# A change to a kernel

A Trainium2 kernel in raw Bass. Each change is traced through the code before it is run; then its result is given, and at the end why.

## The inputs

The reference program's inputs, by name, type and shape:

~~~text
x: float32 [3125, 256]
src: int32 [53125]
dst: int32 [53125]
edge_weight: float32 [53125]
L0_gnn_W0: float32 [128, 256]
L0_gnn_b0: float32 [128]
L0_gnn_W1: float32 [128, 128]
L0_gnn_b1: float32 [128]
L0_mix_wq: float32 [256, 256]
L0_mix_wk: float32 [256, 256]
L0_mix_wv: float32 [256, 256]
L0_mix_wo: float32 [256, 256]
L0_mix_bo: float32 [256]
L0_mix_ln_k_g: float32 [64]
L0_mix_ln_k_b: float32 [64]
L0_mix_ln_v_g: float32 [64]
L0_mix_ln_v_b: float32 [64]
L0_ffn_gate_w: float32 [256, 8]
L0_ffn_gate_b: float32 [8]
L0_ffn_w1: float32 [8, 256, 1024]
L0_ffn_b1: float32 [8, 1024]
L0_ffn_w2: float32 [8, 1024, 256]
L0_ffn_b2: float32 [8, 256]
~~~

## The kernel

This version passes the check below. Parts that the changes do not touch are left out, as marked.

~~~python
from contextlib import ExitStack, contextmanager
import concourse.bass as bass
from concourse import mybir
from concourse.alu_op_type import AluOpType as ALU
F32 = mybir.dt.float32
BF16 = mybir.dt.bfloat16
F16 = mybir.dt.float16
I32 = mybir.dt.int32
ACT = mybir.ActivationFunctionType
AX_X = mybir.AxisListType.X
ds = bass.ds
N = 3125
E = 53125
D = 256
H = 128
P = 128
# ... lines 17 to 22 stand in the diff
NOWHERE = 1 << 20
F = 1024
NH = 8
HD = 64
FMAX = 3.4028234663852886e38
LAST = N - (NT - 1) * P
NP = NT * P
NR = NT + 1
EXTRA = NT
SPARE = 23
NG = NT * NR
# ... lines 34 to 37 left out
WIN = P * WC
SW = NR * WC
# ... lines 40 to 46 left out
XG = ((0, 7), (7, 13), (13, 19), (19, 25))
LG = ((0, 7), (7, 25))
STRIPS = [list(range(4 * k, 4 * k + 4)) for k in range(5)] + [[20, 21, 22], [23, 24]]
NS = len(STRIPS)
# ... lines 51 to 53 left out
ENDW = P + LAST
ENDN = 14
# ... lines 56 to 90 left out
KV_LAG = 5
# ... lines 92 to 96 left out
HELD = 16
# ... lines 98 to 102 left out
def graph_program(nc, a, out):
    ctx = ExitStack()
    with ctx:
# ... lines 106 to 114 left out
        XX = sb("XX", [P, NT, ROW])
        XN, X1 = XX[:, :, 0:D], XX[:, :, D:2 * D]
# ... lines 117 to 119 left out
        RY = sb("RY", [P, 6450])
        RING = sb("RING", [P, 5, 2560])
        W = sb("W", [P, 4096])
# ... lines 123 to 138 left out
        wq_n = hb[:, 5376:5888].rearrange("p (r n) -> p r n", r=2)
        woT = hb[:, 5888:6400].rearrange("p (r n) -> p r n", r=2)
        recs = RY[:, 0:1625].bitcast(BF16).rearrange("p (f n) -> p f n", f=5)
        lead_w = RY[:, 1626:2276]
        S0 = RY[:, 0:NT * H].rearrange("p (t n) -> p t n", n=H)
        Y = RY[:, 3250:6450].rearrange("p (t n) -> p t n", n=H)
        ohk = [RY[:, 3250 + 1152 * i:4402 + 1152 * i].bitcast(BF16) for i in range(2)]
        V = W[:, 0:2340].bitcast(BF16).rearrange("p (b n) -> p b n", b=2)
        khat = [W[:, 2340 + 516 * i:2856 + 516 * i].rearrange("p (g n) -> p g n", n=P + 1) for i in range(2)]
# ... lines 148 to 155 left out
        vacc = RY[:, 6066:6322]
        t1s = W[:, 2340:2852].rearrange("p (c n) -> p c n", c=2)
        kvp = W[:, 2852:3108].rearrange("p (c n) -> p c n", c=2)
        hTs = [W[:, 1024 * i:1024 * i + 1024].rearrange("p (c n) -> p c n", c=2) for i in range(2)]
        ebuf = [W[:, 512 * i:512 * i + 512].rearrange("p (t n) -> p t n", n=H) for i in range(2)]
        zts = [W[:, 2048 + 512 * i:2560 + 512 * i] for i in range(2)]
# ... lines 162 to 164 left out
        wo_n = ring[:, 1024:1536].rearrange("p (r n) -> p r n", r=2)
        W0_n = ring[:, 1536:1792]
        W1_n = ring[:, 1792:1920]
        b1_n = ring[0:NE, 1920:2944]
# ... lines 169 to 177 left out
        own_src = [h[:, 2048:2176] for h in hot_b]
        own_val = [h[:, 2176:2560].rearrange("p (a k) -> p a k", a=3) for h in hot_b]
        slot_of = [2, 3, 4, 0, 1]
# ... lines 181 to 188 left out
        e_tile = ring[:, NP:2 * NP]
        e_int = ring[:, 2 * NP:3 * NP].bitcast(I32)
        e_chunk = ring[:, 3 * NP:3 * NP + 2560]
# ... lines 192 to 205 left out
        iota_n = sb("iota_n", [P, P])
# ... lines 207 to 214 left out
        before = sb("before", [P, P], BF16)
# ... lines 216 to 228 left out
        cols = sb("cols", [P, 3])
# ... lines 230 to 259 left out
        ps = ctx.enter_context(nc.psum_tensor("ps", [P, 8, 512], F32))
        BUILD = (0, 1)
        ACC = 3
# ... lines 263 to 268 left out
        TURN = (2, 7)
        HELD_AT = ((MIXB, 0), (MIXB, D), (KVACC, 0), (KVACC, D), (PROD, 0), (PROD, D), (ACC, 0), (ACC, D), (ACC + 1, 0))
        def mix_out(m):
            bank, at = HELD_AT[max(m - HELD, 0)]
# ... lines 273 to 279 left out
        s_x = [sem(f"s_xg{g}") for g in range(len(XG))]
# ... lines 281 to 308 left out
        s_hot = sem("s_hot")
# ... lines 310 to 314 left out
        s_hevA = sem("s_hevA")
        s_hevD = sem("s_hevD")
        s_hnt = sem("s_hnt")
        s_hrd = sem("s_hrd")
# ... lines 319 to 327 left out
        s_wt5 = sem("s_wt5")
# ... lines 329 to 341 left out
        s_vsum = sem("s_vsum")
# ... lines 343 to 351 left out
        s_zc = sem("s_zc")
        s_zev = [sem(f"s_zev{l}") for l in (0, 1)]
# ... lines 354 to 392 left out
        m_store = sem("m_store")
        m_kept = sem("m_kept")
        m_chunk = sem("m_chunk")
        m_app = sem("m_app")
        m_hev = sem("m_hev")
        m_hnt = sem("m_hnt")
# ... lines 399 to 404 stand in the diff
            with eng.If(count > 1):
                with eng.Fori(1, count) as k:
                    yield k
        block = ctx.enter_context(nc.Block())
        @block.sync
        def _(sp):
            flat = lambda name: a[name].rearrange("(p t) -> p t", t=ET)
            half = lambda name: a[name].rearrange("(r p) n -> p r n", p=P)
# ... lines 413 to 415 left out
            def window(g, j):
                first = sp.value_load(base_i[0:1, ds(j, 1)], min_val=0, max_val=E - WIN)
                for to, name in ((src_w, "src"), (dst_w, "dst"), (val_w, "edge_weight")):
                    sp.dma_start(to[:, ds(j * WC, WC)], a[name][ds(first, WIN)].rearrange("(p c) -> p c", c=WC)).then_inc(s_win[g], 16)
            for g, (t0, t1) in enumerate(GROUPS):
                if g < 2:
                    for j in range(t0, t1):
                        window(g, j)
# ... lines 424 to 433 stand in the diff
                            (cols[:, 0:1], col("L0_gnn_b0")),
                            (cols[0:HD, 1:2], col("L0_mix_ln_k_g")), (cols[HD:P, 1:2], col("L0_mix_ln_k_g")),
                            (cols[0:HD, 2:3], col("L0_mix_ln_k_b")), (cols[HD:P, 2:3], col("L0_mix_ln_k_b"))):
                        sp.dma_start(to, src).then_inc(s_w, 16)
                for x in {0: (1, 2, 3)}.get(g, ()):
                    t0, last = XG[x][0], min(XG[x][1], NT - 1)
# ... lines 440 to 446 stand in the diff
                for to, piece in ((xbuf_dram, blank[:, 0:D]), (rbuf_dram, blank[:, D:ROW])):
                    w = D if to is xbuf_dram else RES
                    sp.dma_start(to[i * XS:(i + 1) * XS, :].rearrange("(p c) d -> p c d", p=P), piece.unsqueeze(1).to_broadcast([P, XS // P, w])).then_inc(s_xz, 16)
            sp.wait_ge(s_rounds, 1)
            with more_rounds(sp):
# ... lines 452 to 458 left out
                sp.dma_start(e_src, flat("src")).then_inc(m_load, 16)
                sp.dma_start(e_val, flat("edge_weight")).then_inc(m_load, 16)
                wide = adj_dram[0:30].rearrange("(k c) p n -> k c p n", c=5)
# ... lines 462 to 475 stand in the diff
                        put(c, jj, False)
                for c in range(2, 5):
                    for jj in range(5):
                        put(c, jj, True)
                with sp.Fori(0, 6) as k:
                    for c in range(5):
                        sp.wait_ge(m_app, k * 5 + c + 1)
                        sp.dma_start(e_chunk, adj_dram[ds(k * 5 + c, 1), :, :].rearrange("a p n -> p (a n)")).then_inc(m_chunk, 16)
                sp.wait_ge(m_app, 31)
                sp.dma_start(e_chunk[:, 0:chunk_width(30)], adj_dram[30, :, 0:chunk_width(30)]).then_inc(m_chunk, 16)
                sp.wait_ge(m_app, 32)
                sp.dma_start(e_chunk[:, 0:chunk_width(31)], adj_dram[31, :, 0:chunk_width(31)]).then_inc(m_chunk, 16)
                sp.wait_ge(m_app, 33)
                sp.wait_ge(m_hrd, NT + 1)
            def weights(e, s):
                for q in range(4):
                    sp.dma_start(w1s[s][32 * q:32 * q + 32, :, :], a["L0_ffn_w1"][ds(e, 1), q * HD:(q + 1) * HD, :].rearrange("a (c i) f -> i (a c) f", i=32)).then_inc(s_wl[s], 16)
                sp.dma_start(w2s[s], a["L0_ffn_w2"][ds(e, 1), :, :].rearrange("a (c p) f -> p (a c) f", p=P)).then_inc(s_wl[s], 16)
# ... lines 494 to 497 left out
            def kept_rows(e, s):
                sp.dma_start(rbs[:, s, :, :], rbuf_dram[ds(e * XS, XS), :].rearrange("(c p) f -> p c f", p=P)).then_inc(s_res[s], 16)
            def before(t0, t1):
                last = min(t1, NT - 1)
                sp.dma_start(out[t0 * P:last * P, :].rearrange("(t p) d -> p t d", p=P), X1[:, t0:last, :]).then_inc(s_pre, 16)
                if t1 == NT:
                    sp.dma_start(out[last * P:N, :], X1[0:LAST, last, :]).then_inc(s_pre, 16)
            for l in (0, 1):
                for q in range(NC):
# ... lines 507 to 520 left out
                    sp.dma_start(RING[:, slot_of[g % 5], 0:w], adj_dram[q, :, 0:w]).then_inc(s_ald[g % 5], 16)
                    if g == NC + 5:
                        sp.wait_ge(s_sum[0], 4)
                        sp.dma_start(HB[:, 0:16, 0:H], a["L0_ffn_gate_w"].rearrange("f e -> (f e)").partition_broadcast(P).rearrange("p (t r) -> p t r", t=16)).then_inc(s_gwb, 16)
# ... lines 525 to 547 left out
        def _(gp):
            gp.iota(ints[:, 0:NT], pattern=[[P, NT]], base=0, channel_multiplier=0).then_inc(s_const, 1)
            gp.memset(ones_f[:, :], 1.0).then_inc(s_const, 1)
            gp.memset(X1[:, NT - 1, :], 0.0).then_inc(s_zero, 1)
# ... lines 552 to 557 left out
            gp.iota(ints[:, 900:900 + SW], pattern=[[0, NR], [1, WC]], base=0, channel_multiplier=0).then_inc(s_const, 1)
# ... lines 559 to 572 left out
            for i in range(2):
                gp.memset(khat[i][:, 2:4, P:P + 1], 1.0).then_inc(s_fill, 1)
            gp.memset(vacc, 0.0).then_inc(s_fill, 1)
            gp.wait_ge(s_fill, 4)
            for it in range(NT + KV_LAG + 1):
                if 1 <= it <= NT:
                    j = it - 1
                    w1, w2, w3 = (recs[:, f, j * NR:(j + 1) * NR] for f in (2, 3, 4))
                    whole = lead_w[:, j * NR:(j + 1) * NR]
                    gp.wait_ge(s_recrd, j + 1)
                    gp.tensor_tensor(whole, w1, w2, ALU.add).then_inc(s_wpart, 1)
                    gp.wait_ge(s_wpart, j + 1)
                    gp.tensor_tensor(whole, whole, w3, ALU.add).then_inc(s_wsum, 1)
                if it > KV_LAG:
# ... lines 587 to 593 stand in the diff
            gp.memset(blank[:, ROW - 1:ROW].bitcast(I32), NOWHERE).then_inc(s_zero, 1)
            gp.wait_ge(s_w, 16 * NWL)
            gp.wait_ge(s_stats, NT)
            for j in range(NT):
                gp.wait_ge(s_xn, j + 1)
                gp.wait_ge(s_bmm, 37 + 4 * j)
                gp.tensor_tensor(X1[:, j, :], X1[:, j, :], bo_b[:, :], ALU.add).then_inc(s_bo, 1)
# ... lines 601 to 627 left out
            for e in range(NE):
                for c in range(4):
                    n = min(P, CAPX - c * P)
                    gp.wait_ge(s_row, 4 * e + c + 1)
                    gp.indirect_dma_start(out[:, :], bass.IndirectOffsetOnAxis(ap=rbs[0:n, e % 2, c, D + 1:RES].bitcast(I32), axis=0),
                                          ybs[0:n, e % 2, c, :], None, bounds_check=N - 1, oob_is_err=False).then_inc(s_out[e % 2], 16)
        @block.scalar
        def _(act):
            half = lambda name: a[name].rearrange("(r p) n -> p r n", p=P)
            act.wait_ge(s_const, 2)
            nc.scalar.activation(rsum[:, 0, 0:1], ones_f[:, 0:1], ACT.Sqrt)
            act.dma_start(X1[:, 0:XG[0][1], :], a["x"][0:XG[0][1] * P, :].rearrange("(j p) d -> p j d", p=P)).then_inc(s_x[0], 16)
            act.dma_start(wk_n, half("L0_mix_wk")).then_inc(s_kvw, 16)
            act.dma_start(wv_n, half("L0_mix_wv")).then_inc(s_kvw, 16)
            act.wait_ge(s_const, 11)
            nc.scalar.copy(before[:, :], before_f).then_inc(s_constb, 1)
            nc.scalar.copy(ident_b[:, :], ident[:, :]).then_inc(s_constb, 1)
            nc.scalar.activation(own_b[:, :], ident[:, :], ACT.Copy, scale=OWN).then_inc(s_constb, 1)
            nc.scalar.copy(upto_b[:, :], upto[:, :]).then_inc(s_constb, 1)
            def others_out():
                act.wait_ge(s_wt, 2)
                for to, bank in ((woT, ps[:, 3, :].rearrange("p (r n) -> p r n", r=2)), (W0T[:, :, :], ps[:, 4, 0:2 * P].rearrange("p (r n) -> p r n", r=2)),
                                 (W1T[:, :], ps[:, 4, 2 * P:3 * P]), (b1T[:, :, :], ps[:, 4, 3 * P:3 * P + 64].rearrange("p (f e) -> p f e", e=NE))):
                    nc.scalar.copy(to, bank).then_inc(s_wtc, 1)
# ... lines 652 to 655 left out
            def normal(j):
                act.wait_ge(s_rstd, 1 if j < LG[0][1] else 2)
                nc.scalar.activation(XN[:, j, :], X1[:, j, :], ACT.Identity, bias=lnb[:, j:j + 1], scale=lnr[:, j:j + 1]).then_inc(s_xn, 1)
            def cast(g):
# ... lines 660 to 663 left out
                nc.scalar.copy(srcf[:, m], src_w[:, n]).then_inc(s_cast, 1)
                nc.scalar.copy(dstf[:, m], dst_w[:, n]).then_inc(s_cast, 1)
                nc.scalar.copy(pay[:, t0 * C2:t1 * C2, 2, :], val_w[:, n].rearrange("p (c i) -> p c i", i=2)).then_inc(s_cast, 1)
            def turned(j):
                act.wait_ge(s_turned, j + 1)
                nc.scalar.copy(XT[:, :, j * P:(j + 1) * P], ps[:, MISC, D:2 * D].rearrange("p (c n) -> p c n", c=2)).then_inc(s_xt, 1)
# ... lines 670 to 679 left out
            def paired(j):
# ... lines 681 to 683 left out
                nc.scalar.copy(ohp[b].rearrange("p (c s i) -> p s c i", s=NR, i=2), ohs[b].rearrange("p (s c i) -> p s c i", c=C2, i=2)).then_inc(s_ohp, 1)
            def kept(j):
                act.wait_ge(s_slotted, j + 1)
                nc.scalar.copy(recs[:, :, j * NR:(j + 1) * NR], ps[:, MISC, 0:5 * NR].rearrange("p (f s) -> p f s", f=5)).then_inc(s_recrd, 1)
            def weigh(u):
                act.wait_ge(s_hot, u + 1)
                act.wait_ge(s_wsum, u + 1)
                blocks = list(enumerate(UNITS[u])) + [(4, (j, SPARE)) for j, s in UNITS[u] if j == s]
                for i, (j, s) in blocks:
                    last = nc.scalar.activation(hot[u % 4][:, 0, i, :], hot[u % 4][:, 0, i, :], ACT.Copy, scale=lead_w[:, j * NR + s:j * NR + s + 1])
                last.then_inc(s_wgt, 1)
            def evac(u):
                n, at = chunk_of(u), place_of(u)
# ... lines 697 to 701 left out
                nc.scalar.copy(RING[:, n % 2, at:at + w], ps[:, u % 2, 0:w]).then_inc(s_bev, 1)
                if u == last_unit(n):
                    act.wait_ge(s_bev, u + 1)
                    w = chunk_width(n)
                    act.dma_start(adj_dram[n, :, 0:w], RING[:, n % 2, 0:w]).then_inc(s_ast[n % 2], 16)
            def strip_out(k):
# ... lines 708 to 714 stand in the diff
                nc.scalar.copy(wkvT[:, c, :], ps[:, 4 + c, :]).then_inc(s_wtc, 1)
            for j in range(3):
                normal(j)
            starts = [t0 for t0, _ in GROUPS]
# ... lines 719 to 724 stand in the diff
                if it + 1 in starts:
                    cast(starts.index(it + 1))
                if it + 3 < NT:
# ... lines 728 to 731 left out
                    nc.scalar.activation(hrs[:, g % 2, :], hvar[:, g % 2, :], ACT.Sqrt).then_inc(s_hroot, 1)
                if it < NT:
                    paired(it)
# ... lines 735 to 746 stand in the diff
            def zout(l, k):
                w = width((STRIPS, Z1)[l][k])
# ... lines 749 to 755 stand in the diff
                act.wait_ge(s_nm[l], k + 1)
                ge(act, s_sm[0] if l == 0 else s_sum[1], k - 1)
                for i in range(len((STRIPS, Z1)[l][k])):
                    src = ps[:, TURN[k % 2], i * P:(i + 1) * P] if l == 0 else ebuf[k % 2][:, i, :]
                    last = nc.scalar.activation(ebuf[k % 2][:, i, :], src, ACT.Exp, bias=nmx[:, k % 2, i:i + 1], accum_out=rsum[:, k % 2, i:i + 1])
                last.then_inc(s_ex[l], 1)
            def tanh(l, k):
                w = len((STRIPS, Z1)[l][k])
# ... lines 764 to 812 left out
            def hidden(e):
                for f in range(8):
# ... lines 815 to 817 left out
                    nc.scalar.activation(hmT[:, f, 0:CAPX], ps[:, 2 + f % 3, 0:CAPX], ACT.Relu, bias=b1T[:, f, e:e + 1]).then_inc(s_hidv, 1)
# ... lines 819 to 824 left out
        def _(dve):
# ... lines 826 to 912 left out
            def slot(j):
# ... lines 914 to 923 left out
                v.tensor_tensor(V[:, b, :].rearrange("p (c f s i) -> p c f s i", f=5, s=NR, i=2),
                                ohp[b].rearrange("p (c s i) -> p c s i", s=NR, i=2).unsqueeze(2).to_broadcast([P, C2, 5, NR, 2]),
                                pay[:, j * C2:(j + 1) * C2, :, :].unsqueeze(3).to_broadcast([P, C2, 5, NR, 2]),
# ... lines 927 to 939 left out
            def normed(m):
                ge(dve, s_kvt, m - 1)
                ge(dve, s_vsum, m - 1)
# ... lines 943 to 948 stand in the diff
                n, (j, s) = len(b), b[0]
                own = [t for t, g in b if t == g]
# ... lines 951 to 956 stand in the diff
                            v.tensor_scalar(h[:, a, 4, :], iota_n[:, :], recs[:, a, i:i + 1], None, ALU.is_equal)
                    v.tensor_tensor(h[:, :, 0:n, :], iota_n[:, :].unsqueeze(1).unsqueeze(1).to_broadcast([P, 2, n, P]),
                                    recs[:, 0:2, j * NR + s:j * NR + s + n].unsqueeze(3).to_broadcast([P, 2, n, P]), ALU.is_equal).then_inc(s_hot, 1)
                    return
                if u == LEAD:
                    dve.wait_ge(s_recrd, NT)
                heads = [j * NR + s, j * NR + s + 2] if u < NT * (NS - 1) else [t * NR + place_in(s) for t in range(j, j + n // 2)]
# ... lines 964 to 974 stand in the diff
                for h, fields, every in views:
                    last = v.tensor_tensor(h[:, 1:4], h[:, 3:4].to_broadcast([P, 3, P, fields.shape[-1]]), wide(fields[:, 2:5], 3), ALU.mult)
                last.then_inc(s_hot, 1)
            def strip_out(k):
# ... lines 979 to 985 stand in the diff
                v.tensor_copy(Y[:, t, :], ps[:, HNB, D:D + H]).then_inc(s_hrd, 1)
            def mixed(m):
                dve.wait_ge(s_mixp, mixes_to_bank(m))
                dve.wait_ge(s_bo, m + 1)
                v.tensor_tensor(X1[:, m, :], X1[:, m, :], mix_out(m), ALU.add).then_inc(s_mrd, 1)
            heads = lambda x: x.rearrange("p (h d) -> p h d", d=HD)
            g_v = gvb[:, 0, :].unsqueeze(1).to_broadcast([P, 2, HD])
            b_v = gvb[:, 1, :].unsqueeze(1).to_broadcast([P, 2, HD])
            kv_t, kv_u = heads(sq[:, 0:P]), heads(sq[:, P:2 * P])
            def kv_scaled(c):
# ... lines 996 to 1002 left out
                link(v.tensor_scalar(k2, k2, cols[:, 1:2], None, ALU.mult))
            def kv_summed(c):
                k2 = heads(kvp[:, c, :])
                link(v.tensor_tensor(kv_t, heads(ps[:, PROD, c * P:(c + 1) * P]), g_v, ALU.mult))
                link(v.tensor_scalar(kv_u, b_v, float(N), None, ALU.mult))
                link(v.tensor_tensor(kv_t, kv_t, kv_u, ALU.add))
                link(v.tensor_scalar(kv_t, kv_t, cols[:, 2:3], None, ALU.mult))
                link(v.tensor_tensor(k2, k2, kv_t, ALU.add))
                link(v.tensor_scalar(k2, k2, 1.0 / N, None, ALU.mult))
# ... lines 1012 to 1018 stand in the diff
                dve.wait_ge(s_stats, LG[g][1])
                variance(slice(*LG[g]))
            def scales(g):
                t = slice(*LG[g])
# ... lines 1023 to 1030 left out
            ends = [strip_end(k) for k in range(NS)]
# ... lines 1032 to 1085 left out
            with more_rounds(dve):
# ... lines 1087 to 1090 left out
                dve.wait_ge(s_hevA, NS)
                dve.wait_ge(m_iota, 1)
                v.tensor_copy(e_iota, e_int)
                v.memset(e_tile, 0.0)
# ... lines 1095 to 1099 left out
                with dve.Fori(0, NT) as j:
                    with dve.Fori(0, ET) as c:
                        dve.wait_ge(m_mm, j * ET + c + 1)
                        v.tensor_scalar(e_dot, iota_n[0:EP, :], e_dstf[:, ds(c, 1)], e_val[:, ds(c, 1)], ALU.is_equal, ALU.mult)
                        v.tensor_scalar(e_row, e_iota[0:EP, :], e_srcf[:, ds(c, 1)], None, ALU.is_equal).then_inc(m_pair, 1)
# ... lines 1105 to 1108 left out
                    v.tensor_copy(e_tile[:, 0:8 * CHUNK].rearrange("p (q n) -> p q n", q=8), ps[:, :, 0:CHUNK]).then_inc(m_add, 1)
                    dve.wait_ge(m_prep, j + 2)
                dve.sem_inc(m_hev, 1)
# ... lines 1112 to 1118 stand in the diff
                        v.tensor_copy(HB[:, ds(t, 1), :].rearrange("p a n -> p (a n)"), ps[:, HNB, 0:D])
                        v.tensor_copy(Y[:, ds(t, 1), :].rearrange("p a n -> p (a n)"), ps[:, HNB, D:D + H]).then_inc(m_hrd, 1)
                with dve.Fori(0, NS - 1) as k:
                    strip(k, 4, k * 5 + 6)
                strip(NS - 1, 1, 33)
                dve.wait_ge(m_hrd, NT + 1)
            for k in range(NS):
                b, n = k % 2, len(STRIPS[k])
                t = slice(STRIPS[k][0], STRIPS[k][0] + n)
# ... lines 1128 to 1131 left out
                v.tensor_tensor(S0[:, t, :], ebuf[b][:, 0:n, :], rrec[:, b, 0:n].unsqueeze(2).to_broadcast([P, n, P]), ALU.mult).then_inc(s_sm[0], 1)
                dve.wait_ge(s_sm[0], k + 1)
                v.tensor_tensor(tbuf[b][:, 0:n, :], S0[:, t, :], HB[:, t, 0:H], ALU.add).then_inc(s_sum[0], 1)
                dve.wait_ge(s_tanh[0], k + 1)
                link(v.tensor_tensor(X1[:, t, 0:H], X1[:, t, 0:H], tbuf[b][:, 0:n, :], ALU.add))
# ... lines 1137 to 1152 left out
            def finished(k):
                b, n, t = k % 2, len(Z1[k]), span(k)
                dve.wait_ge(s_tanh[1], k + 1)
                v.tensor_tensor(X1[:, t, H:D], X1[:, t, H:D], tbuf[b][:, 0:n, :], ALU.add).then_inc(s_x1, 1)
# ... lines 1157 to 1174 left out
            def chosen(k):
                n, t = len(GATES[k]), block_of(k)
                wide = lambda x: x.unsqueeze(2).to_broadcast([P, n, NE])
# ... lines 1178 to 1190 left out
                v.tensor_tensor(tb, tb, wide(best), ALU.subtract).then_inc(s_tb, 1)
# ... lines 1192 to 1198 left out
                else:
                    v.tensor_tensor(OH8[:, t, :], each(iota_e[:, :]), wide(eid), ALU.is_equal).then_inc(s_one8, 1)
# ... lines 1201 to 1303 left out
        def _(pe):
# ... lines 1305 to 1320 left out
            def others():
                pe.wait_ge(s_wt5, 16 * 5)
# ... lines 1323 to 1344 left out
            def slots(j):
                b = j % 2
                k = ohk[b].rearrange("p (c k i) -> p c k i", k=P, i=2)
                p = V[:, b, :].rearrange("p (c f s i) -> p c f s i", f=5, s=NR, i=2)
                pe.wait_ge(s_pay, j + 1)
                ge(pe, s_recrd, j)
                for c in range(WC):
                    last = nc.tensor.matmul(ps[:, MISC, 0:5 * NR], k[:, c // 2, :, c % 2], p[:, c // 2, :, :, c % 2], start=(c == 0), stop=(c == WC - 1))
                last.then_inc(s_slotted, 1)
            def turn(m):
# ... lines 1355 to 1357 left out
                flip(ps[:, MISC, D:D + P], XN[:, m, 0:P])
                flip(ps[:, MISC, D + P:2 * D], XN[:, m, P:2 * P]).then_inc(s_turned, 1)
            def product(m):
                pe.wait_ge(s_xt, m + 1)
                ge(pe, s_sq, m)
                for c in range(2):
                    last = nc.tensor.matmul(ps[:, PROD, :], XT[:, c, m * P:(m + 1) * P], wkvT[:, c, :], start=(c == 0), stop=(c == 1))
# ... lines 1365 to 1371 stand in the diff
            def build(u):
                o = ps[:, u % 2, :]
                h = hot[u % 4]
                piece = lambda a, i, w: pair_b[u % 4][:, a, i // 2, 0:w, i % 2]
                ge(pe, s_bev, u - 1)
                pe.wait_ge(s_wgt if u < LEAD else s_hot, u + 1)
                for i, (j, s) in enumerate(UNITS[u]):
                    c = width(t for _, t in UNITS[u][:i])
                    w = width([s])
                    if u < LEAD:
# ... lines 1382 to 1384 left out
                        continue
                    for f in range(3):
                        last = nc.tensor.matmul(o[:, c:c + w], piece(0, i, P), piece(1 + f, i, w), start=(f == 0), stop=(f == 2 and j != s))
                    if j == s:
                        for f in range(3):
                            last = nc.tensor.matmul(o[:, c:c + w], own_src[u % 4], own_val[u % 4][:, f, 0:w], start=False, stop=(f == 2))
                last.then_inc(s_bmm, 1)
            def apply(u):
                k = strip_of(u)
                w = width(STRIPS[k])
                at = RING[:, chunk_of(u) % 2, place_of(u):]
                pe.wait_ge(s_bev, u + 1)
                if UNITS[u][0][0] == 0:
                    ge(pe, s_hevA, k)
# ... lines 1399 to 1405 stand in the diff
                pe.wait_ge(s_hevA, k + 1)
                pe.wait_ge(s_hevD, k + 1)
                ge(pe, s_hrd, t)
                nodes(hTs[k % 2], t - STRIPS[k][0])
                last_of_nodes[0].then_inc(s_hnt, 1)
            last_of_nodes = [None]
            def nodes(ht, i):
# ... lines 1413 to 1415 left out
                nc.tensor.matmul(ps[:, HNB, D:D + H], c0, W0T[:, 0, :], start=True, stop=False, skip_group_check=True)
                last_of_nodes[0] = nc.tensor.matmul(ps[:, HNB, D:D + H], c1, W0T[:, 1, :], start=False, stop=True, skip_group_check=True)
# ... lines 1418 to 1425 left out
            for it in range(NU + 4):
                if it < NT:
                    product(it)
                if it < NT:
                    ranks(it)
                if it == 2:
# ... lines 1432 to 1439 stand in the diff
                    for c in range(2):
                        nc.tensor.matmul(ps[:, PROD, NE:2 * NE], ones_f[:, :], gate_w[:, c, :], start=(c == 0), stop=(c == 1))
# ... lines 1442 to 1451 stand in the diff
                    nc.tensor.matmul(ps[:, PROD, 0:D], ones_f[:, :], vacc, start=True, stop=True).then_inc(s_vtot, 1)
                if it == T1_AT:
                    pe.wait_ge(s_kvp, 4)
                    for c in range(2):
                        last = nc.tensor.matmul(ps[:, MIXB, c * D:(c + 1) * D], kvp[:, c, :], wq_n[:, c, :], start=True, stop=True)
# ... lines 1457 to 1479 left out
            with nc.body("pe_edges_general", valid_engines=bass.OrderedEngineSet([pe.engine])), pe.Fori(1, count):
# ... lines 1481 to 1484 left out
                def edges(start):
                    for q in range(8):
                        last = nc.tensor.matmul(ps[:, q, 0:CHUNK], e_dot, e_row[:, q * CHUNK:(q + 1) * CHUNK], start=start, stop=True, skip_group_check=True)
# ... lines 1488 to 1494 left out
                        edges(False)
                pe.wait_ge(m_add, NT + 1)
                def rows(w, tiles, loaded, across=512, first=0):
# ... lines 1498 to 1504 stand in the diff
                    pe.wait_ge(m_hev, k + 2)
                    for i in range(w):
                        pe.wait_ge(m_hrd, k * 4 + i + 1)
                        nodes(hTs[0], i)
                        last_of_nodes[0].then_inc(m_hnt, 1)
                with pe.Fori(0, NS - 1) as k:
                    pe.wait_ge(m_hev, k + 1)
# ... lines 1512 to 1514 left out
                pe.wait_ge(m_hev, NS)
                rows(LAST, range(0, ENDN), 31 * 16, ENDW, P)
                rows(LAST, range(ENDN, NT), 32 * 16, ENDW, P)
                outs(NS - 1, 1)
                pe.wait_ge(m_hrd, NT + 1)
            nc.switch_bb("pe_edges_done")
            def strip(l, k, inserts):
                tiles = (STRIPS, Z1)[l][k]
                w = width(tiles)
                o = ps[:, k % 2, 0:w]
                first, across, per = tiles[0] % 4 * P, 4 * P, 5
                if tiles == STRIPS[-1]:
                    first, across, per = 0, ENDW, ENDN
                shared, again = l == 1 and k == NZ - 3, l == 1 and k == NZ - 2
                if k >= 2:
                    pe.wait_ge(s_zev[l], k - 1)
                elif l == 0:
                    pe.wait_ge(s_bev, NU)
                else:
                    pe.wait_ge(s_zev[0], NS - 1 + k % 2)
                for j in range(NT):
# ... lines 1536 to 1538 left out
                        pe.wait_ge(s_ald[g % 5], 16 * (g // 5 + 1))
                    if k == 0:
                        if l == 0:
# ... lines 1542 to 1549 stand in the diff
                        f()
            def turns(l, k):
                b = k % 2
                pe.wait_ge(s_zev[l], k + 1)
# ... lines 1554 to 1557 left out
                elif l == 1:
                    pe.wait_ge(s_ex[0], NS - 1 + k % 2)
                for i in range(len((STRIPS, Z1)[l][k])):
                    o, z = ps[:, TURN[b], i * P:(i + 1) * P], zts[b][:, i * P:(i + 1) * P]
# ... lines 1562 to 1581 left out
            def counts(k):
# ... lines 1583 to 1595 left out
                nc.tensor.matmul(o, ones_b[:, :], sums, start=False, stop=True, skip_group_check=True).then_inc(s_cnt, 1)
# ... lines 1597 to 1664 left out
~~~

## The check

Each version is built for the chip and then run in the instruction-level simulator with its race detector on. The run must end, and the outputs must be finite and agree with the reference within bounds. A version can fail by a data race, a semaphore race, a deadlock, NaN or inf, wrong values, a read of memory that it has not written, or a refusal by the build. The simulator fills memory that was never written with NaN and refuses most reads of bytes that still belong to an earlier tile.

## Change 1, to the kernel above

~~~diff
--- before.py
+++ after.py
@@ -17,6 +17,7 @@
 NT = 25
 NE = 8
 CAPX = 489
+HALF = P // 2
 XS = 512
 RES = 256 + 2
 ROW = 256 + RES
@@ -399,6 +400,8 @@
         m_hrd = sem("m_hrd")
         s_row = sem("s_row")
         s_out = [sem(f"s_out{i}") for i in range(2)]
+        def both(x):
+            return x.rearrange("p (r k) -> p r k", r=2)[:, :, 0:LAST]
         @contextmanager
         def more_rounds(eng):
             count = eng.value_load(rounds[0:1, 0:1], min_val=1, max_val=2)
@@ -424,10 +427,7 @@
                 else:
                     with sp.Fori(t0, t1) as j:
                         window(g, j)
-                if g == 1:
-                    for to, src in ((wo_n, half("L0_mix_wo")), (wq_n, half("L0_mix_wq")), (W0_n, a["L0_gnn_W0"]),
-                                    (W1_n, a["L0_gnn_W1"]), (b1_n, a["L0_ffn_b1"])):
-                        sp.dma_start(to, src).then_inc(s_wt5, 16)
+                if g == 2:
                     for to, src in ((gate_w[:, :, :], half("L0_ffn_gate_w")), (bo_b[:, :], a["L0_mix_bo"].partition_broadcast(P)), (gb1_b[:, :], a["L0_gnn_b1"].partition_broadcast(P)),
                             (gate_b[:, :], a["L0_ffn_gate_b"].partition_broadcast(P)),
                             (gvb[:, 0, :], a["L0_mix_ln_v_g"].partition_broadcast(P)), (gvb[:, 1, :], a["L0_mix_ln_v_b"].partition_broadcast(P)),
@@ -440,7 +440,8 @@
                     sp.dma_start(X1[:, t0:last, :], a["x"][t0 * P:last * P, :].rearrange("(j p) d -> p j d", p=P)).then_inc(s_x[x], 16)
                     if XG[x][1] == NT:
                         sp.wait_ge(s_zero, 1)
-                        sp.dma_start(X1[0:LAST, last, :], a["x"][last * P:N, :]).then_inc(s_x[x], 16)
+                        for r in (0, HALF):
+                            sp.dma_start(X1[r:r + LAST, last, :], a["x"][last * P:N, :]).then_inc(s_x[x], 16)
             sp.wait_ge(s_zero, 3)
             for i in range(8):
                 sp.wait_ge(s_bev, 44 + 10 * i)
@@ -462,14 +463,17 @@
                 def put(c, jj, last):
                     j = c * 5 + jj
                     sp.wait_ge(m_add, j + 2)
-                    sp.dma_start(wide[:, ds(c, 1), :, jj * 512:(jj + 1) * 512].rearrange("k a p n -> (a p) k n"),
-                                 e_tile[:, 0:6 * 512].rearrange("p (k n) -> p k n", k=6)).then_inc(m_store, 16)
+                    parts = ((0, P, 0),) if not last or j < NT - 1 else ((0, HALF, 0), (HALF, P, 0))
+                    for p0, p1, q0 in parts:
+                        sp.dma_start(wide[:, ds(c, 1), p0:p1, jj * 512:(jj + 1) * 512].rearrange("k a p n -> (a p) k n"),
+                                     e_tile[q0:q0 + p1 - p0, 0:6 * 512].rearrange("p (k n) -> p k n", k=6)).then_inc(m_store, 16)
                     if last:
                         to = adj_dram[30 + j // ENDN, :, j % ENDN * ENDW:(j % ENDN + 1) * ENDW]
                     else:
                         to = adj_dram[30][:, ds(c * 5 * ENDW + jj * ENDW, ENDW)]
-                    sp.dma_start(to, e_tile[:, STRIPS[-1][0] * P:STRIPS[-1][0] * P + ENDW]).then_inc(m_store, 16)
-                    sp.wait_ge(m_store, j * 32 + 32)
+                    for p0, p1, q0 in parts:
+                        sp.dma_start(to[p0:p1], e_tile[q0:q0 + p1 - p0, STRIPS[-1][0] * P:STRIPS[-1][0] * P + ENDW]).then_inc(m_store, 16)
+                    sp.wait_ge(m_store, j * 32 + 32 * len(parts))
                     sp.sem_inc(m_kept, 1)
                 with sp.Fori(0, 2) as c:
                     for jj in range(5):
@@ -587,7 +591,9 @@
                     m = it - KV_LAG - 1
                     gp.wait_ge(s_khat, m + 1)
                     ge(gp, s_vsum, m)
-                    gp.tensor_tensor(vacc.rearrange("p (c n) -> p c n", c=2), vacc.rearrange("p (c n) -> p c n", c=2), khat[m % 2][:, 2:4, 0:P], ALU.add).then_inc(s_vsum, 1)
+                    r = P if m < NT - 1 else LAST
+                    total = vacc.rearrange("p (c n) -> p c n", c=2)[0:r]
+                    gp.tensor_tensor(total, total, khat[m % 2][0:r, 2:4, 0:P], ALU.add).then_inc(s_vsum, 1)
             gp.wait_ge(s_m, 1)
             gp.memset(blank, 0.0).then_inc(s_blank, 1)
             gp.wait_ge(s_blank, 1)
@@ -708,7 +714,11 @@
                 w = width(STRIPS[k])
                 act.wait_ge(s_app, strip_end(k) + 1)
                 ge(act, s_hnt, 4 * (k - 1))
-                nc.scalar.copy(hTs[k % 2][:, 0, 0:w], ps[:, ACC, 0:w]).then_inc(s_hevA, 1)
+                n = w if k < NS - 1 else P
+                last = nc.scalar.copy(hTs[k % 2][:, 0, 0:n], ps[:, ACC, 0:n])
+                if k == NS - 1:
+                    last = nc.scalar.copy(both(hTs[k % 2][:, 0, P:2 * P]), ps[:, ACC, P:w].unsqueeze(1).to_broadcast([P, 2, LAST]))
+                last.then_inc(s_hevA, 1)
             roots(0)
             act.wait_ge(s_wt, 1)
             for c in range(2):
@@ -719,6 +729,10 @@
             for it in range(NU + 3):
                 if it < NT:
                     turned(it)
+                if it == 1:
+                    for to, src in ((wo_n, half("L0_mix_wo")), (wq_n, half("L0_mix_wq")), (W0_n, a["L0_gnn_W0"]),
+                                    (W1_n, a["L0_gnn_W1"]), (b1_n, a["L0_ffn_b1"])):
+                        act.dma_start(to, src).then_inc(s_wt5, 16)
                 u = it - BUILD_IT
                 if 0 <= u < LEAD:
                     weigh(u)
@@ -735,12 +749,12 @@
                     squares(it)
                 if it == 2:
                     roots(1)
-                if 1 <= it <= NT:
-                    kept(it - 1)
                 if 0 <= u < NU:
                     evac(u)
                     if u - 1 in [strip_end(k) for k in range(NS)]:
                         strip_out(strip_of(u - 1))
+                if 1 <= it <= NT:
+                    kept(it - 1)
                 if it == 2:
                     others_out()
             strip_out(NS - 1)
@@ -749,7 +763,11 @@
                 act.wait_ge(s_zc, Z_ENDS[l][k])
                 ge(act, s_zt[l], k - 1)
                 if l == 0:
-                    nc.scalar.activation(zts[k % 2][:, 0:w], ps[:, k % 2, 0:w], ACT.Identity, bias=cols[:, 0:1]).then_inc(s_zev[l], 1)
+                    n = w if k < NS - 1 else P
+                    last = nc.scalar.activation(zts[k % 2][:, 0:n], ps[:, k % 2, 0:n], ACT.Identity, bias=cols[:, 0:1])
+                    if k == NS - 1:
+                        last = nc.scalar.activation(both(zts[k % 2][:, P:2 * P]), ps[:, k % 2, P:w].unsqueeze(1).to_broadcast([P, 2, LAST]), ACT.Identity, bias=cols[:, 0:1])
+                    last.then_inc(s_zev[l], 1)
                 else:
                     nc.scalar.copy(zts[k % 2][:, 0:w], ps[:, k % 2, 0:w]).then_inc(s_zev[l], 1)
             def ex(l, k):
@@ -943,6 +961,7 @@
                 g, i = m // KT, m % KT
                 v.tensor_tensor(khat[m % 2][:, :, 0:P].rearrange("p g (h d) -> p g h d", d=HD), KC[m % 6].rearrange("p (g h d) -> p g h d", g=4, d=HD),
                                 hrs[:, g % 2, i * NH:(i + 1) * NH].rearrange("p (g h) -> p g h", g=4).unsqueeze(3).to_broadcast([P, 4, 2, HD]), ALU.mult).then_inc(s_khat, 1)
+            twice = lambda x: x.rearrange("p n (r k) -> p n r k", r=2)
             def hots(u):
                 ge(dve, s_bmm, u - 3)
                 b = UNITS[u]
@@ -951,6 +970,12 @@
                 if u < LEAD:
                     dve.wait_ge(s_wsum, u + 1)
                     h = hot[u % 4]
+                    if j == NT - 1:
+                        v.tensor_tensor(twice(h[:, 0, 0:n, :]), iota_n[:, 0:HALF].unsqueeze(1).unsqueeze(1).to_broadcast([P, n, 2, HALF]),
+                                        recs[:, 0, j * NR + s:j * NR + s + n].unsqueeze(2).unsqueeze(3).to_broadcast([P, n, 2, HALF]), ALU.is_equal)
+                        v.tensor_tensor(h[:, 1, 0:n, :], iota_n[:, :].unsqueeze(1).to_broadcast([P, n, P]),
+                                        recs[:, 1, j * NR + s:j * NR + s + n].unsqueeze(2).to_broadcast([P, n, P]), ALU.is_equal).then_inc(s_hot, 1)
+                        return
                     for t in own:
                         i = t * NR + SPARE
                         for a in range(2):
@@ -964,11 +989,19 @@
                 views = [(pair_b[u % 4][:, :, c], recs[:, :, first:first + 2], iota_p[:, :].rearrange("p (k i) -> p k i", i=2)) for c, first in enumerate(heads)]
                 for h, fields, every in views:
                     wide = lambda x, m: x.unsqueeze(2).to_broadcast([P, m, P, x.shape[-1]])
+                    if j == NT - 1:
+                        v.tensor_tensor(h[:, 0].rearrange("p (r k) i -> p r k i", r=2), every[:, 0:HALF].unsqueeze(1).to_broadcast([P, 2, HALF, 2]),
+                                        fields[:, 0].unsqueeze(1).unsqueeze(1).to_broadcast([P, 2, HALF, 2]), ALU.is_equal)
+                        last = v.tensor_tensor(h[:, 3], every, fields[:, 1].unsqueeze(1).to_broadcast([P, P, 2]), ALU.is_equal)
+                        continue
                     last = v.tensor_tensor(h[:, 0:4:3], every.unsqueeze(1).to_broadcast([P, 2, P, fields.shape[-1]]), wide(fields[:, 0:2], 2), ALU.is_equal)
                 last.then_inc(s_eq, 1)
                 for t in own:
                     i = t * NR + SPARE
-                    v.tensor_scalar(own_src[u % 4], iota_n[:, :], recs[:, 0, i:i + 1], None, ALU.is_equal)
+                    if t < NT - 1:
+                        v.tensor_scalar(own_src[u % 4], iota_n[:, :], recs[:, 0, i:i + 1], None, ALU.is_equal)
+                    else:
+                        v.tensor_scalar(own_src[u % 4].rearrange("p (r k) -> p r k", r=2), iota_n[:, 0:HALF].unsqueeze(1).to_broadcast([P, 2, HALF]), recs[:, 0, i:i + 1], None, ALU.is_equal)
                     for f in range(3):
                         v.tensor_scalar(own_val[u % 4][:, f, :], iota_n[:, :], recs[:, 1, i:i + 1], recs[:, 2 + f, i:i + 1], ALU.is_equal, ALU.mult)
                 dve.wait_ge(s_eq, u + 1 - LEAD)
@@ -979,7 +1012,11 @@
                 w = width(STRIPS[k])
                 dve.wait_ge(s_app, strip_end(k) + 1)
                 ge(dve, s_hnt, 4 * (k - 1))
-                v.tensor_copy(hTs[k % 2][:, 1, 0:w], ps[:, ACC + 1, 0:w]).then_inc(s_hevD, 1)
+                n = w if k < NS - 1 else P
+                last = v.tensor_copy(hTs[k % 2][:, 1, 0:n], ps[:, ACC + 1, 0:n])
+                if k == NS - 1:
+                    last = v.tensor_copy(both(hTs[k % 2][:, 1, P:2 * P]), ps[:, ACC + 1, P:w].unsqueeze(1).to_broadcast([P, 2, LAST]))
+                last.then_inc(s_hevD, 1)
             def hn_out(t):
                 dve.wait_ge(s_hnt, t + 1)
                 v.tensor_copy(HB[:, t, :], ps[:, HNB, 0:D])
@@ -1012,7 +1049,7 @@
                 v.memset(kvp[0:HD, c, HD:P], 0.0).then_inc(s_kvp, 1)
                 v.memset(kvp[HD:P, c, 0:HD], 0.0).then_inc(s_kvp, 1)
             def stats(x):
-                dve.wait_ge(s_x[x], 16 if XG[x][1] < NT else 32)
+                dve.wait_ge(s_x[x], 16 if XG[x][1] < NT else 48)
                 for j in range(*XG[x]):
                     v.bn_stats(bst[:, j, :], X1[:, j, :]).then_inc(s_stats, 1)
             def variances(g):
@@ -1112,7 +1149,11 @@
                 dve.sem_inc(m_hrd, 1)
                 def strip(k, w, chunks):
                     dve.wait_ge(m_app, chunks)
-                    v.tensor_copy(hTs[0][:, :, 0:w * P], ps[:, ACC:ACC + 2, 0:w * P]).then_inc(m_hev, 1)
+                    if w > 1:
+                        v.tensor_copy(hTs[0][:, :, 0:w * P], ps[:, ACC:ACC + 2, 0:w * P]).then_inc(m_hev, 1)
+                    else:
+                        v.tensor_copy(hTs[0][:, :, 0:P].rearrange("p c (r k) -> p c r k", r=2)[:, :, :, 0:LAST],
+                                      ps[:, ACC:ACC + 2, 0:LAST].unsqueeze(2).to_broadcast([P, 2, 2, LAST])).then_inc(m_hev, 1)
                     for i in range(w):
                         t = k * 4 + i
                         dve.wait_ge(m_hnt, t + 1)
@@ -1365,7 +1406,7 @@
                 last.then_inc(s_prod, 1)
             def kvprod(m):
                 pe.wait_ge(s_khat, m + 1)
-                k = khat[m % 2]
+                k = khat[m % 2][0:P if m < NT - 1 else LAST]
                 for c in range(2):
                     last = nc.tensor.matmul(ps[:, KVACC, c * (P + 1):(c + 1) * (P + 1)], k[:, c, 0:P], k[:, 2 + c, :], start=(m == 0 and c == 0), stop=True, skip_group_check=True)
                 last.then_inc(s_kvt, 1)
@@ -1399,7 +1440,8 @@
                     ge(pe, s_hevD, k)
                 for i, j in enumerate(sorted({j for j, _ in UNITS[u]})):
                     for dd in range(2):
-                        last = nc.tensor.matmul(ps[:, ACC + dd, 0:w], XN[:, j, dd * H:(dd + 1) * H], at[:, i * w:(i + 1) * w], start=(j == 0), stop=True, skip_group_check=True)
+                        r = slice(0, P) if j < NT - 1 else slice(dd * HALF, dd * HALF + LAST)
+                        last = nc.tensor.matmul(ps[:, ACC + dd, 0:w], XN[r, j, dd * H:(dd + 1) * H], at[r, i * w:(i + 1) * w], start=(j == 0), stop=True, skip_group_check=True)
                 last.then_inc(s_app, 1)
             def hidden_node(t):
                 k = strip_with(t)
@@ -1432,8 +1474,6 @@
                     others()
                 if it == APPLY_IT:
                     pe.wait_ge(s_wtc, 6)
-                if 1 <= it <= NT:
-                    slots(it - 1)
                 if it == FOUND_AT + 1:
                     pe.wait_ge(s_found, 1)
                     pe.wait_ge(s_mv, 1)
@@ -1442,10 +1482,12 @@
                     nc.tensor.matmul(ps[0:1, PROD, 0:1], found[:, :], ones_f[:, 0:1], start=True, stop=True).then_inc(s_found, 1)
                 if 0 <= it - BUILD_IT < NU:
                     build(it - BUILD_IT)
+                if 1 <= it <= NT:
+                    slots(it - 1)
+                if KV_LAG <= it < NT + KV_LAG:
+                    kvprod(it - KV_LAG)
                 if it + 1 < NT:
                     turn(it + 1)
-                if KV_LAG <= it < NT + KV_LAG:
-                    kvprod(it - KV_LAG)
                 if it == NT + KV_LAG:
                     pe.wait_ge(s_vsum, NT)
                     pe.wait_ge(s_sq, NT)
@@ -1498,7 +1540,8 @@
                     pe.wait_ge(m_chunk, loaded)
                     for i, j in enumerate(tiles):
                         for dd in range(2):
-                            last = nc.tensor.matmul(ps[:, ACC + dd, 0:w], XN[:, j, dd * H:(dd + 1) * H], e_chunk[:, i * across + first:i * across + first + w],
+                            r = slice(0, P if j < NT - 1 else LAST)
+                            last = nc.tensor.matmul(ps[:, ACC + dd, 0:w], XN[r, j, dd * H:(dd + 1) * H], e_chunk[r, i * across + first:i * across + first + w],
                                                     start=(j == 0), stop=True, skip_group_check=True)
                     last.then_inc(m_app, 1)
                 def outs(k, w):
@@ -1542,8 +1585,10 @@
                             pe.wait_ge(s_hrd, j + 1)
                         else:
                             pe.wait_ge(s_sm[0], strip_with(j) + 1)
-                    last = nc.tensor.matmul(o, (Y if l == 0 else S0)[:, j, :], RING[:, slot_of[g % 5], i * across + first:i * across + first + w],
-                                            start=(j == 0), stop=(j == NT - 1), skip_group_check=True)
+                    at = i * across + first
+                    for r, lo, hi in ((slice(0, P), 0, w),) if j < NT - 1 else ((slice(0, LAST), 0, w // 2), (slice(HALF, HALF + LAST), w // 2, w)):
+                        last = nc.tensor.matmul(o[:, lo:hi], (Y if l == 0 else S0)[r, j, :], RING[r, slot_of[g % 5], at + lo:at + hi],
+                                                start=(j == 0), stop=(j == NT - 1), skip_group_check=True)
                     if j == NT - 1 or i == per - 1 and not shared:
                         last.then_inc(s_zc, 1)
                     for f in inserts.get(j, ()):
~~~

### Trace

1. Hunks in order.
 - HALF = 64. LAST = 3125 - 24*128 = 53. `both(x)` views 128 columns as 2x64 and keeps 53 of each.
 - SP: the five s_wt5 loads leave g == 1. The s_w loads move to g == 2. The last x tile is loaded at partitions 0 and 64.
 - SP `put`: the last tile is stored in two halves, both from rows 0:64, with a new m_store target.
 - Pool: vacc sums only 53 rows of the last khat.
 - ACT: strip_out doubles columns, the s_wt5 loads arrive at it == 1, kept moves after evac, and zout doubles columns.
 - DVE: hots doubles source one-hots for j == 24, strip_out doubles, stats waits 48, and the general strip doubles.
 - PE: kvprod uses 53 rows; apply and rows use row slices; slots goes after build; turn goes after kvprod; strip() splits tile 24 into two matmuls.

2. The x load. `sp.wait_ge(s_zero, 1)` follows the memset of X1[:, 24, :]. Then 16 for tiles 19..23 plus 2*16 gives 48, and stats waits 48. Rows 0:53 and 64:117 hold x; the remaining rows are zero. The out store takes X1[0:LAST], so the copy does not leak there.

3. Does the copy count twice in the key/value sums? kvprod slices khat to 53 rows for m = 24, and vacc adds [0:53]. Both matmul operands come from the same sliced k, so K agrees. Closed.

4. Weight loads. The five DMAs still raise s_wt5 to 80, which is what `others()` awaits at PE it == 2. ACT issues them at it == 1 behind `turned(1)`; PE makes turn(1) at it == 0, so ACT reaches them without needing it == 2. In the printed lines wq_n is first read after that same PE wait. The s_w group keeps its count, and `window` has no wait that could tie it to s_w. Whether GROUPS has a third entry is in a left-out line; the `else` with Fori for g >= 2 implies it.

5. Does PE's new order deadlock? At iteration it, PE does product, build(it-B), slots(it-1), kvprod, turn, with B = BUILD_IT. ACT does turned, weigh(it-B), evac(it-B), kept(it-1). weigh(u) needs s_wsum u+1, which Pool gives after s_recrd u+1, from kept(u) in ACT iteration u+1. The former order already needed B >= 2, so kept(u) precedes weigh(u). evac(u) needs build(u), now issued ahead of slots on PE, matching ACT's order. ACT's strip_out, now before kept, first occurs after u = 24, at it >= 27, when all kept calls (it <= 25) are done. kvprod before turn waits on s_khat for tile it-5; no printed line makes that depend on turn(it+1). No cycle shows.

6. The MISC bank. slots writes columns 0:130 and turn writes 256:512. product(it) waits `s_xt` it+1, so ACT has read turn(it) before slots(it-1) writes. The guard between kept's read and turn's write is in left-out lines 1355-1357; slots still precedes turn on PE, so the index relation is unchanged.

7. One-hot shapes. For lead units, `twice(h[:, 0, 0:n, :])` is [P,n,2,64], iota broadcasts to it, and recs [P,n] becomes [P,n,1,1]. The s_hot increment is on the second DVE instruction, behind the first. Pair units: h[:,0] is [P,2,64,2], every[:,0:64] and fields[:,0] broadcast to it, and h[:,3] is written next. The mult reads h[:,3] after the s_eq wait. In the last strip a unit covers two tiles from j; 25 tiles leave tile 24 alone, so j == 24 catches it. own_src gets the same doubling for t = 24. Source values below 53 give rows k and 64+k.

8. Stale columns. For k = 6, hTs[0] receives 0:128, then 128+0..52 and 128+64..116. Columns 53..63 and 117..127 keep strip 4's data, width 512, so they are written and finite. zts[0] likewise. The rows they produce in Y and S0 are excluded by the slices 0:53 and 64:117. The uncounted first copies on ACT and DVE precede the counted second on the same queue.

9. General path. For j = 24, four stores give 64, so the count is 768 + 64 = 832, and the wait is 24*32 + 32*2 = 832. For symbolic j `not last` short-circuits. DRAM rows 0:64 and 64:128 both get e_tile[0:64]. rows() reads 53 rows. The w == 1 copy is [P,2,2,53] on both sides.

10. apply for j = 24: dd = 0 uses partitions 0:53 into bank ACC, dd = 1 uses 64:117 into ACC + 1. Operand starts 0 and 64 are legal row positions. Can the two row tiles collide? They write banks 3 and 4. The preceding K = 128 matmuls occupy all row groups, so they do not overlap either tile. Closed by `ACC + dd`.

11. strip() for j = 24: `for r, lo, hi in (... (slice(0, LAST), 0, w // 2), (slice(HALF, HALF + LAST), w // 2, w))` writes `o[:, lo:hi]`, with `o = ps[:, k % 2, 0:w]`. At k = 0, w = 512: rows 0:53 write columns 0:256 of bank 0; rows 64:117 write columns 256:512 of bank 0. M is 128, so both reach all four quadrants. Does anything order them? They are consecutive on PE, with no semaphore wait between, and they sit in different row groups, so they run concurrently, as the tiling section of the Trainium skill's TensorE page describes for distinct row positions. The skill's PSUM page says different row tiles may not access one bank at the same time, that software must keep them apart, and that such writes raise a collision at four or more columns. Disjoint columns do not help, because the guard is by bank and quadrant.

12. Is it confined to one strip? The loop runs for every k of l = 0 and l = 1. At l = 0, k = 6, w = 181 gives 90 and 91 columns in bank 0, again the same bank. Only the second matmul carries s_zc, a later increment that orders nothing between the pair. Values would agree if serialised: start is False for both and the columns are disjoint, so no accumulation bits are lost.

13. Weighing. The data doubling, counts and wait targets are consistent. The one uncovered access is the pair in strip(): two row tiles into bank k % 2 with nothing between them, on every schedule, first met at l = 0, k = 0, j = 24. The forecast is a PSUM bank conflict reported as a race. The doubt is whether the detector follows row-tile concurrency inside the one TensorE queue; if it treats that queue as ordered, the version gives right values.

Verdict before the run: it fails with a data race (chance of passing: 36 in 100).

### Result

The version failed with a data race.

~~~text
PsumBankConflict: PSUM bank conflict (core 0): PE WRITE(ps) and the earlier PE WRITE(ps) both use PSUM bank 0, partitions 0-31, and nothing orders them: the earlier instruction is PE instruction #2985 and engine PE is only synchronized with PE instructions through #2946. PSUM collision: two Tensor Engine matmuls from different row tiles (stationary operands at SBUF partitions 0 and 64, tiling mode 64x128) write the same PSUM bank quadrant (partitions 0-127 and 0-127) without ordering. The PE array runs different row tiles of one tiling mode concurrently; on trn2 this is NRT error 1004 (PSUM_COLLISION) at 4 or more fp32 columns per matmul and silently wrong sums at 1-2 columns.
Prior Instruction I-10440 :  PE Matmult wait:S[s_hrd]>=25 out=[dt.float32@ps_set:[[4096, 128], [1, 256]]] in=[dt.float32@RING_set+4608:[[12800, 53], [1, 256]], dt.float32@RY_set+6322:[[6450, 53], [1, 128]]] start_tensor_calc=False stop_tensor_calc=True tile_size=(64, 128) tile_position=(0, 0) 
Current Instruction I-10441 :  PE Matmult out=[dt.float32@ps_set+256:[[4096, 128], [1, 256]]] in=[dt.float32@RING_set+824064:[[12800, 53], [1, 256]], dt.float32@RY_set+419122:[[6450, 53], [1, 128]]] start_tensor_calc=False stop_tensor_calc=True tile_size=(64, 128) tile_position=(64, 0)  update:S[s_zc]++1
~~~

## Trying a fix

Step 11 found this. I-10440 reads 53 rows from partition 0 and I-10441 from partition 64, both with `tile_size=(64, 128)`. They write columns 0:256 and 256:512 of bank 0. One row tile per bank is needed, and `slice(0, LAST)` supplies it.

~~~diff
--- before.py
+++ after.py
@@ -1587,7 +1587,7 @@
                             pe.wait_ge(s_sm[0], strip_with(j) + 1)
                     at = i * across + first
-                    for r, lo, hi in ((slice(0, P), 0, w),) if j < NT - 1 else ((slice(0, LAST), 0, w // 2), (slice(HALF, HALF + LAST), w // 2, w)):
-                        last = nc.tensor.matmul(o[:, lo:hi], (Y if l == 0 else S0)[r, j, :], RING[r, slot_of[g % 5], at + lo:at + hi],
-                                                start=(j == 0), stop=(j == NT - 1), skip_group_check=True)
+                    r = slice(0, P if j < NT - 1 else LAST)
+                    last = nc.tensor.matmul(o, (Y if l == 0 else S0)[r, j, :], RING[r, slot_of[g % 5], at:at + w],
+                                            start=(j == 0), stop=(j == NT - 1), skip_group_check=True)
                     if j == NT - 1 or i == per - 1 and not shared:
                         last.then_inc(s_zc, 1)
~~~

One matmul now covers all `w` columns from rows 0:53, which hold every real source of tile 24, so the second row tile and its write to the bank are gone. `s_zc` still rises once per counted place. `apply` keeps its two row tiles in separate banks. The remaining risk lies in later, left-out code that could meet the copied rows 64:117 of the last tile. Chance of passing: 83 in 100.

The patched version passed the check.

The pass confirms the cure, though the patched version was not run on a chip. "One row tile per bank is needed" is too strong: two row tiles may share a bank if software orders them. The patch gives up the row-tile overlap in `strip()`, and the doubled columns of both `strip_out` helpers and `zout` stay, though `strip()` no longer reads the copied rows. `apply` needs no mending: its row tiles write `ACC + dd`.

## Why change 1 failed

The Trainium skill's PSUM page states the rule: different row tiles may not access one PSUM bank at the same time, and software must order them. Before the change, tile 24 was one matmul over all partitions, so there was no second row tile. A chip would meet the fault too: for such writes the page reports measured error 1004 at four or more columns per matmul.

The trace in hindsight. The forecast of failure was right, and step 11 decided it, with the right bank, rows and columns. Two numbers recount correctly: in step 12, 181 columns split into 90 and 91, and in step 9, 24 earlier tiles at 32 each plus 64 give 832. Step 4 leaned on the unprinted GROUPS and step 6 on the left-out lines of `turn`. The doubt in step 13, whether the detector follows row-tile concurrency inside one queue, is settled: it does. The `apply` split into `ACC + dd` stands earlier in the PE queue and raised nothing in the failing run, as step 10 argued, and the patched version passed with it in place.

To carry over. When matmuls may run at once as different row tiles, check that they write different PSUM banks or different quadrants of a bank, or are ordered; disjoint columns of one bank are not enough.
